# A change to a kernel

A Trainium2 kernel in Tile for eight cores. Each change is traced through the code before it is run; then its result is given, and at the end why.

## The inputs

From the reference program:

~~~python
kernel_name = 'mk_xattn_seq_d1_seqx_r4_086c36'
~~~

The reference program's inputs, by name, type and shape, before any split over the cores:

~~~text
x: bfloat16 [8, 256, 256]
ctx_1024: bfloat16 [8, 77, 256]
L0_xattn_wq: bfloat16 [256, 256]
L0_xattn_bq: bfloat16 [256]
L0_xattn_wk: bfloat16 [256, 256]
L0_xattn_bk: bfloat16 [256]
L0_xattn_wv: bfloat16 [256, 256]
L0_xattn_bv: bfloat16 [256]
L0_xattn_wo: bfloat16 [256, 256]
L0_xattn_bo: bfloat16 [256]
L0_xattn_ln1_g: bfloat16 [256]
L0_xattn_ln1_b: bfloat16 [256]
L0_xattn_ln2_g: bfloat16 [256]
L0_xattn_ln2_b: bfloat16 [256]
L0_xattn_w1: bfloat16 [256, 1024]
L0_xattn_b1: bfloat16 [1024]
L0_xattn_w2: bfloat16 [1024, 256]
L0_xattn_b2: bfloat16 [256]
~~~

## The kernel

This version passes the check below.

~~~python
import concourse.bass as bass
import concourse.tile as tile
from concourse import mybir
from concourse.kernels.custom_comms.operand import get_peer_info
from concourse.libnrt import ArmIdentity
from concourse.masks import make_identity
BF = mybir.dt.bfloat16
F32 = mybir.dt.float32
ALU = mybir.AluOpType
ACTF = mybir.ActivationFunctionType
AX = mybir.AxisListType
ET = mybir.EngineType
POOL = mybir.EngineType.Pool
NODE = 128
SK = 77
KA = 64
KB = SK - KA
RB = 8 * KB
HD = 16
E = 256
EPS = 1e-5
P = 128
WARM = 16
def input_shard_spec():
    batch = ("core_a", "core_b", "hbm")
    return {"x": (batch, None, None), "ctx_1024": (batch, None, None)}
def kernel(tc: tile.TileContext, ins: dict, outs: list) -> None:
    nc = tc.nc
    out = outs[0]
    w = {k.replace("L0_xattn_", ""): v for k, v in ins.items()}
    V, A, G, T, S = nc.vector, nc.scalar, nc.gpsimd, nc.tensor, nc.sync
    with (
        tc.sbuf_pool(name="sb", bufs=1) as sb,
        tc.psum_pool(name="ps", bufs=1) as ps,
    ):
        y = [sb.tile([P, 8, E], BF, name=f"y{h}") for h in range(2)]
        own = [y[h][:, 0, :] for h in range(2)]
        recv = [y[h][:, 1:8, :] for h in range(2)]
        x = [sb.tile([P, E], BF, name=f"x{h}") for h in range(2)]
        ctx = sb.tile([P, E], BF, name="ctx")
        wq = sb.tile([P, 2, E], BF, name="wq")
        wk = sb.tile([P, 2, E], BF, name="wk")
        wv = sb.tile([P, 2, E], BF, name="wv")
        wo = sb.tile([P, 2, E], BF, name="wo")
        w1 = sb.tile([P, 2, 4 * E], BF, name="w1")
        w2 = sb.tile([P, 8, E], BF, name="w2")
        col = {
            k: sb.tile([P, 2], BF, name=f"c_{k}") for k in ("ln1_g", "ln1_b", "bq", "bk", "bv")
        }
        b1r = sb.tile([P, 4 * E], BF, name="b1r")
        b2b = sb.tile([P, E], BF, name="b2b")
        res = sb.tile([P, P], F32, name="res")
        bor = sb.tile([P, E], BF, name="bor")
        g2b = sb.tile([P, E], BF, name="g2b")
        b2r = sb.tile([P, E], BF, name="b2r")
        ones = sb.tile([P, P], BF, name="ones")
        ident = sb.tile([P, P], BF, name="ident")
        dmy = sb.tile([P, E], BF, name="dmy")
        mask8 = sb.tile([P, 8], BF, name="mask8")
        maskB = sb.tile([P, 8], F32, name="maskB")
        maskV = sb.tile([P, 2, 16], F32, name="maskV")
        maskK = sb.tile([P, 8, KA], BF, name="maskK")
        selA = sb.tile([P, 8, KA], BF, name="selA")
        selB = sb.tile([P, 8, KB], BF, name="selB")
        vA = sb.tile([P, 16, HD + 1], BF, name="vA")
        vB = sb.tile([P, 16, HD + 1], BF, name="vB")
        def wview(a):
            return a[:, :].rearrange("(k p) n -> p k n", p=P)
        def cview(a):
            return a[:].rearrange("(m p) -> p m", p=P)
        def loadc(eng, k):
            eng.dma_start(out=col[k][:], in_=cview(w[k]))
        mneg = sb.tile([P, 4, P], BF, name="mneg")
        region = tc.manual_schedule(engines={ET.PE, ET.DVE, ET.Activation, ET.Pool, ET.SP})
        region.__enter__()
        bank = lambda b, shape, dt, name: ps.tile(shape, dt, name=name, tag=f"b{b}", bufs=1)
        S.dma_start(out=ctx[:SK], in_=w["ctx_1024"][0])
        S.dma_start(out=x[0][:], in_=w["x"][0, 0:P, :])
        S.dma_start(out=wk[:], in_=wview(w["wk"]))
        S.dma_start(out=x[1][:], in_=w["x"][0, P : 2 * P, :])
        loadc(S, "bk")
        S.dma_start(out=wq[:], in_=wview(w["wq"]))
        loadc(S, "bq")
        S.dma_start(out=wv[:], in_=wview(w["wv"]))
        A.preload_act_table_set("natural_log_exp_and_others")
        loadc(G, "ln1_g")
        loadc(G, "ln1_b")
        V.memset(dmy[:], 0.0)
        nhalf = sb.tile([P, 1], F32, name="nhalf")
        st = sb.tile([P, 5, 9], F32, name="st")
        V.memset(st[:, :, 6:8], 0.0)
        V.memset(st[:, :, 8:9], E * EPS)
        V.memset(nhalf[:], -0.5)
        V.memset(mask8[:], 1.0)
        V.memset(maskB[:], 1.0)
        V.memset(maskV[:], 0.0)
        V.memset(maskV[0:KA, 0, 0:16:2], 1.0)
        V.memset(maskV[KA:P, 0, 1:16:2], 1.0)
        V.memset(mneg[:], 0.0)
        V.memset(ones[:], 1.0)
        V.tensor_copy(b1r[:].rearrange("p (a b) -> p a b", a=4), dmy[:].unsqueeze(1).to_broadcast([P, 4, E]))
        V.tensor_copy(bor[:], dmy[:])
        V.tensor_copy(b2r[:], dmy[:])
        def band(t, n):
            G.affine_select(
                out=t[:], in_=t[:], compare_op=ALU.is_ge, fill=0.0, base=0, pattern=[[-n, 8]], channel_multiplier=1
            )
            G.affine_select(
                out=t[:], in_=t[:], compare_op=ALU.is_ge, fill=0.0, base=n - 1, pattern=[[n, 8]], channel_multiplier=-1
            )
        band(mask8, HD)
        make_identity(nc, ident[:])
        gf = sb.tile([P, 2], F32, name="gf")
        G.tensor_copy(maskK[:], mask8[:].unsqueeze(2).to_broadcast([P, 8, KA]))
        G.tensor_copy(gf[:], col["ln1_g"][:])
        G.tensor_copy(selA[:], ident[:, :8].unsqueeze(2).to_broadcast([P, 8, KA]))
        G.tensor_copy(selB[:], ident[:, :8].unsqueeze(2).to_broadcast([P, 8, KB]))
        band(maskB, KB)
        G.memset(vA[:], 0.0)
        G.tensor_copy(vA[:, :, HD], maskV[:, 0, :])
        S.dma_start(out=bor[0:1, :], in_=w["bo"][:].unsqueeze(0))
        loadc(S, "bv")
        S.dma_start(out=b1r[0:1, :], in_=w["b1"][:].unsqueeze(0))
        S.dma_start(out=wo[:], in_=wview(w["wo"]))
        S.dma_start(out=w1[:], in_=wview(w["w1"]))
        S.dma_start(out=g2b[:], in_=w["ln2_g"][:].unsqueeze(0).to_broadcast([P, E]))
        S.dma_start(out=b2r[0:1, :], in_=w["ln2_b"][:].unsqueeze(0))
        S.dma_start(out=b2b[:], in_=w["b2"][:].unsqueeze(0).to_broadcast([P, E]))
        S.dma_start(out=w2[:], in_=wview(w["w2"]))
        dps = bank(7, [P, E], F32, "dps")
        def spin(n, c):
            for _ in range(n):
                T.matmul(dps[:, :c], dmy[:, :P], dmy[:, :c], start=True, stop=True)
        spin(15, E)
        mv = sb.tile([P, 3, 2], F32, name="mv")
        lv = sb.tile([P, 3], F32, name="lv")
        rstd = sb.tile([P, 3], F32, name="rstd")
        rows = [ctx[:SK], x[0][:], x[1][:]]
        hat = [sb.tile([P, E], BF, name=f"hat{i}") for i in range(3)]
        npart = [SK, P, P]
        tT = [[sb.tile([P, npart[i]], BF, name=f"tT{i}{k}") for k in range(2)] for i in range(3)]
        def stats(i):
            V.bn_stats(st[: npart[i], i, 0:6], rows[i])
        def aggr(i):
            n = npart[i]
            V.bn_aggr(mv[:n, i, :], st[:n, i, :])
        def rsq(i):
            n = npart[i]
            A.activation(lv[:n, i : i + 1], mv[:n, i, 1:2], ACTF.Ln)
            A.activation(rstd[:n, i : i + 1], lv[:n, i : i + 1], ACTF.Exp, scale=-0.5)
        def norm(eng, i):
            n = npart[i]
            eng.tensor_scalar(
                hat[i][:n], rows[i], mv[:n, i, 0:1], rstd[:n, i : i + 1], ALU.subtract, ALU.mult
            )
        def flip(i, tp):
            n = npart[i]
            for k in range(2):
                T.transpose(tp[k], hat[i][:n, k * P : (k + 1) * P], ident[:n, :n])
        def gain(eng, i, k, tp):
            if eng is V:
                V.tensor_scalar(
                    tT[i][k][:], tp[k], col["ln1_g"][:, k : k + 1], col["ln1_b"][:, k : k + 1], ALU.mult, ALU.add
                )
            else:
                A.activation(
                    tT[i][k][:], tp[k], ACTF.Identity, scale=gf[:, k : k + 1], bias=col["ln1_b"][:, k : k + 1]
                )
        qT = [[sb.tile([P, P], BF, name=f"qT{h}{m}") for m in range(2)] for h in range(2)]
        def project_q(h, m, qps):
            for k in range(2):
                T.matmul(qps, wq[:, k, m * P : (m + 1) * P], tT[1 + h][k][:], start=k == 0, stop=k == 1)
        def evac_q(eng, h, m, qps):
            b = col["bq"][:, m : m + 1]
            if eng is V:
                V.tensor_scalar(qT[h][m][:], qps, b, None, ALU.add)
            else:
                A.activation(qT[h][m][:], qps, ACTF.Identity, bias=b)
        stats(0)
        aggr(0)
        rsq(0)
        stats(1)
        aggr(1)
        rsq(1)
        norm(V, 0)
        tp0 = [bank(k, [P, SK], BF, f"tp0{k}")[:] for k in range(2)]
        flip(0, tp0)
        spin(2, P)
        stats(2)
        norm(V, 1)
        tp1 = [bank(2 + k, [P, P], BF, f"tp1{k}")[:] for k in range(2)]
        flip(1, tp1)
        aggr(2)
        gain(V, 0, 0, tp0)
        gain(A, 0, 1, tp0)
        rsq(2)
        kps = [bank(4 + m, [P, SK], F32, f"kps{m}") for m in range(2)]
        kT = [sb.tile([P, SK], BF, name=f"kT{m}") for m in range(2)]
        kA = [sb.tile([P, 8, KA], BF, name=f"kA{m}") for m in range(2)]
        kB = [sb.tile([P, 8, KB], BF, name=f"kB{m}") for m in range(2)]
        for m in range(2):
            for k in range(2):
                T.matmul(kps[m][:], wk[:, k, m * P : (m + 1) * P], tT[0][k][:], start=k == 0, stop=k == 1)
        gain(V, 1, 0, tp1)
        gain(A, 1, 1, tp1)
        V.tensor_scalar(kT[0][:], kps[0][:], col["bk"][:, 0:1], None, ALU.add)
        A.activation(kT[1][:], kps[1][:], ACTF.Identity, bias=col["bk"][:, 1:2])
        qps0 = [bank(6, [P, P], F32, "qps00")[:], bank(0, [P, P], F32, "qps01")[:]]
        for m in range(2):
            project_q(0, m, qps0[m])
        spin(2, P)
        def spread(eng, m, half):
            hh = slice(4 * half, 4 * half + 4)
            eng.tensor_tensor(
                kA[m][:, hh, :],
                kT[m][:, :KA].unsqueeze(1).to_broadcast([P, 4, KA]),
                maskK[:, hh, :],
                ALU.mult,
            )
        def spread_b(eng, m):
            eng.tensor_tensor(
                kB[m][:],
                kT[m][:, KA:].unsqueeze(1).to_broadcast([P, 8, KB]),
                maskK[:, :, :KB],
                ALU.mult,
            )
        norm(V, 2)
        tp2 = [bank(4 + k, [P, P], BF, f"tp2{k}")[:] for k in range(2)]
        flip(2, tp2)
        spread(V, 0, 0)
        spread_b(V, 0)
        evac_q(A, 0, 0, qps0[0])
        gain(A, 2, 1, tp2)
        evac_q(A, 0, 1, qps0[1])
        spread(V, 0, 1)
        gain(V, 2, 0, tp2)
        spread_b(V, 1)
        spread(G, 1, 0)
        spread(G, 1, 1)
        mT = [[sb.tile([P, P], BF, name=f"mT{h}{m}") for m in range(2)] for h in range(2)]
        pA = [[sb.tile([P, 4, P], BF, name=f"pA{h}{m}") for m in range(2)] for h in range(2)]
        pB = [sb.tile([P, 2, P], BF, name=f"pB{h}") for h in range(2)]
        def raw(h, m, half, b):
            hh = slice(4 * half, 4 * half + 4)
            s = bank(b, [P, 4, SK], F32, f"s{h}{m}{half}")
            T.matmul(s[:, :, :KA], qT[h][m][:], kA[m][:, hh, :], start=True, stop=False, skip_group_check=True)
            T.matmul(s[:, :, KA:], qT[h][m][:], kB[m][:, hh, :], start=False, stop=True, skip_group_check=True)
            return s
        def rowmax(h, m, half, s):
            V.tensor_reduce(
                mneg[:, 2 * h + m, 4 * half : 4 * half + 4], s[:], AX.X, ALU.max, negate=True
            )
        def flip_max(eng, h, m, b):
            mtp = bank(b, [P, P], BF, f"mtp{h}{m}")
            T.transpose(mtp[:], mneg[:, 2 * h + m, :], ident[:])
            if eng is V:
                V.tensor_copy(mT[h][m][:], mtp[:])
            else:
                A.activation(mT[h][m][:], mtp[:], ACTF.Identity)
        def scores(h, m, b, ts=range(4)):
            sT = b if 0 not in ts else bank(b, [P, 4, P], F32, f"sT{h}{m}")
            for t in ts:
                T.matmul(
                    sT[:, t, :], kA[m][:, 2 * t : 2 * t + 2, :], qT[h][m][:],
                    start=t == 0, stop=False, skip_group_check=True,
                )
            return sT
        def scores_b(h, b):
            sT = bank(b, [P, 2, P], F32, f"sTb{h}")
            for m in range(2):
                T.matmul(
                    sT[:RB, m, :], kB[m][:], qT[h][m][:], start=m == 0, stop=False, skip_group_check=True
                )
            return sT
        def shift(h, m, sT):
            for t in range(4):
                T.matmul(
                    sT[:, t, :], selA[:, 2 * t : 2 * t + 2, :], mT[h][m][:],
                    start=False, stop=t == 3, skip_group_check=True,
                )
            A.activation(pA[h][m][:], sT[:], ACTF.Exp, scale=0.25)
        def shift_mm_b(h, sT, ms=range(2)):
            for m in ms:
                T.matmul(
                    sT[:RB, m, :], selB[:], mT[h][m][:], start=False, stop=m == 1, skip_group_check=True
                )
        def expo_b(h, sT):
            A.activation(pB[h][:RB], sT[:RB], ACTF.Exp, scale=0.25)
        aps = [None, None]
        accs = [None, None]
        def residual(h, b):
            acc = bank(b, [P, 4, P], F32, f"aps{h}")
            accs[h] = acc
            aps[h] = acc[:, :2, :].rearrange("p a b -> p (a b)")
            T.matmul(aps[h], ident[:], x[h][:], start=True, stop=False, skip_group_check=True)
        def residual_v(h):
            T.matmul(aps[h], ones[:], bor[:], start=False, stop=False, skip_group_check=True)
            if h == 0:
                T.matmul(
                    aps[h], col["bv"][:, 1:2].to_broadcast([P, P]), wo[:, 1, :],
                    start=False, stop=False, skip_group_check=True,
                )
        cA = sb.tile([P, 2, 2, KA], BF, name="cA")
        cB = sb.tile([P, 2, 8, KB], BF, name="cB")
        A.activation(cA[:, 0], tT[0][0][:, :KA].unsqueeze(1).to_broadcast([P, 2, KA]), ACTF.Identity)
        A.activation(cB[:, 0], tT[0][0][:, KA:].unsqueeze(1).to_broadcast([P, 8, KB]), ACTF.Identity)
        G.tensor_copy(cA[:, 1], tT[0][1][:, :KA].unsqueeze(1).to_broadcast([P, 2, KA]))
        G.tensor_copy(cB[:, 1], tT[0][1][:, KA:].unsqueeze(1).to_broadcast([P, 8, KB]))
        for m in range(2):
            G.tensor_copy(maskV[:, 1, 8 * m : 8 * m + 8], maskB[:])
        G.tensor_copy(vB[:RB, :, HD], maskV[:RB, 1, :])
        v3 = lambda a: a.rearrange("p (a b) -> p a b", a=16)
        s0 = raw(0, 0, 0, 1)
        s1 = raw(0, 0, 1, 2)
        sT00 = scores(0, 0, 3)
        rowmax(0, 0, 0, s0)
        rowmax(0, 0, 1, s1)
        qps1 = bank(4, [P, 2, P], F32, "qps1")
        for m in range(2):
            project_q(1, m, qps1[:, m, :])
        s2 = raw(0, 1, 0, 5)
        evac_q(A, 1, 0, qps1[:, 0, :])
        evac_q(A, 1, 1, qps1[:, 1, :])
        s3 = raw(0, 1, 1, 1)
        def shift_mm(h, m, sT, ts=range(4)):
            for t in ts:
                T.matmul(
                    sT[:, t, :], selA[:, 2 * t : 2 * t + 2, :], mT[h][m][:],
                    start=False, stop=t == 3, skip_group_check=True,
                )
        def expo(h, m, sT):
            A.activation(pA[h][m][:], sT[:], ACTF.Exp, scale=0.25)
        vps = [None, None]
        def project_v(i, b):
            n, c = ((P, cA), (RB, cB))[i]
            vps[i] = bank(b, [P, E], F32, f"vps{i}")
            for k in range(2):
                T.matmul(vps[i][:n], c[:, k, :, :], wv[:, k, :], start=k == 0, stop=k == 1)
        def flip_max_pe(h, m, b):
            mtp = bank(b, [P, P], BF, f"mtp{h}{m}")
            T.transpose(mtp[:], mneg[:, 2 * h + m, :], ident[:])
            return mtp
        vall = sb.tile([P, 16, HD], BF, name="vall")
        project_v(0, 7)
        flip_max(A, 0, 0, 0)
        rowmax(0, 1, 0, s2)
        rowmax(0, 1, 1, s3)
        s4 = raw(1, 0, 0, 2)
        rowmax(1, 0, 0, s4)
        A.activation(vA[0:KA, 0:16:2, :HD], v3(vps[0][0:KA])[:, 0:16:2, :], ACTF.Identity)
        A.activation(vA[KA:P, 1:16:2, :HD], v3(vps[0][KA:P])[:, 1:16:2, :], ACTF.Identity)
        sT01 = scores(0, 1, 6, range(2))
        project_v(1, 4)
        A.activation(vall[:RB], v3(vps[1][:RB]), ACTF.Identity)
        G.tensor_tensor(
            vB[:RB, :, :HD], vall[:RB], maskV[:RB, 1, :].unsqueeze(2).to_broadcast([RB, 16, HD]), ALU.mult
        )
        s5 = raw(1, 0, 1, 5)
        shift_mm(0, 0, sT00, range(2))
        flip_max(V, 0, 1, 0)
        rowmax(1, 0, 1, s5)
        shift_mm(0, 0, sT00, range(2, 4))
        expo(0, 0, sT00)
        s6 = raw(1, 1, 0, 1)
        rowmax(1, 1, 0, s6)
        scores(0, 1, sT01, range(2, 4))
        sTb0 = scores_b(0, 7)
        shift_mm(0, 1, sT01)
        expo(0, 1, sT01)
        s7 = raw(1, 1, 1, 2)
        rowmax(1, 1, 1, s7)
        shift_mm_b(0, sTb0)
        expo_b(0, sTb0)
        flip_max(V, 1, 0, 0)
        sT10 = scores(1, 0, 3)
        sT11 = scores(1, 1, 1, range(2))
        on = [sb.tile([P, 16, HD], BF, name=f"on{h}") for h in range(2)]
        oT = [sb.tile([P, 2, P], BF, name=f"oT{h}") for h in range(2)]
        rs = [sb.tile([P, 16], F32, name=f"rs{h}") for h in range(2)]
        ops = {}
        def attend_a(h, banks):
            n = 16 // len(banks)
            ops[h] = n, [bank(b, [P, n, HD + 1], F32, f"ops{h}{b}") for b in banks]
            for m in range(2):
                for t in range(4):
                    i = 8 * m + 2 * t
                    T.matmul(
                        ops[h][1][i // n][:, i % n : i % n + 2, :], pA[h][m][:, t, :], vA[:, i : i + 2, :],
                        start=i % n == 0, stop=False, skip_group_check=True,
                    )
        def attend_b(h):
            n, o = ops[h]
            for m in range(2):
                i = 8 * m
                T.matmul(
                    o[i // n][:, i % n : i % n + 8, :], pB[h][:RB, m, :], vB[:RB, i : i + 8, :],
                    start=False, stop=i % n + 8 == n, skip_group_check=True,
                )
        def attend_norm(h):
            n, o = ops[h]
            for i, part in enumerate(o):
                V.reciprocal(rs[h][:, n * i : n * i + n], part[:, :, HD])
        def attend_scale(h):
            n, o = ops[h]
            for i, part in enumerate(o):
                c = slice(n * i, n * i + n)
                V.tensor_tensor(
                    on[h][:, c], part[:, :, :HD], rs[h][:, c].unsqueeze(2).to_broadcast([P, n, HD]), ALU.mult
                )
        def evac_o(h, k, src):
            if (h, k) == (0, 1):
                V.tensor_copy(oT[h][:, k], src)
            elif k == 1:
                A.activation(oT[h][:, k], src, ACTF.Identity, bias=col["bv"][:, k : k + 1])
            else:
                V.tensor_scalar(oT[h][:, k], src, col["bv"][:, k : k + 1], None, ALU.add)
        def flip_o_half(h, k, b):
            otp = bank(b, [P, P], BF, f"otp{h}{k}")
            T.transpose(otp[:], on[h][:, 8 * k : 8 * k + 8].rearrange("p a b -> p (a b)"), ident[:])
            evac_o(h, k, otp[:])
        def project_o(h):
            for k in range(2):
                T.matmul(aps[h], oT[h][:, k, :], wo[:, k, :], start=False, stop=k == 1, skip_group_check=True)
        mv2 = sb.tile([P, 2, 2], F32, name="mv2")
        rs2 = sb.tile([P, 2], F32, name="rs2")
        xc = [sb.tile([P, E], BF, name=f"xc{h}") for h in range(2)]
        dg = [sb.tile([P, P], BF, name=f"dg{h}") for h in range(2)]
        yT = [[sb.tile([P, P], BF, name=f"yT{h}{k}") for k in range(2)] for h in range(2)]
        hT = [sb.tile([P, 8, P], BF, name=f"hT{h}") for h in range(2)]
        def ln2(h):
            V.bn_stats(st[:, 3 + h, 0:6], aps[h])
        def ln2_var(h):
            V.bn_aggr(mv2[:, h, :], st[:, 3 + h, :])
            G.tensor_tensor(rs2[:, h : h + 1], mv2[:, h, 1:2], nhalf[:], ALU.pow)
        def ln2_center(h):
            V.scalar_tensor_tensor(xc[h][:], aps[h], mv2[:, h, 0:1], g2b[:], ALU.subtract, ALU.mult)
        def ln2_diag(h):
            V.tensor_scalar(dg[h][:], ident[:], rs2[:, h : h + 1], None, ALU.mult)
        ytp = {}
        groups = {}
        slots = {}
        def ln2_bias(h, k, b):
            if h == 0:
                ytp[h, k] = groups[1, b][0][:, 3, :]
            else:
                ytp[h, k] = bank(b, [P, P], F32, f"ytp{h}{k}")[:]
            T.matmul(
                ytp[h, k], b2r[:, k * P : (k + 1) * P], ones[:], start=h == 1, stop=False, skip_group_check=True
            )
        def flip_y(h):
            for k in range(2):
                T.matmul(
                    ytp[h, k], xc[h][:, k * P : (k + 1) * P], dg[h][:],
                    start=False, stop=True, skip_group_check=True,
                )
            V.tensor_copy(yT[h][0][:], ytp[h, 0])
            A.activation(yT[h][1][:], ytp[h, 1], ACTF.Identity)
        def ffn1_bias(h, b, ms):
            if b is None:
                groups[h, b] = accs[0], ms[0] - 2
            elif (h, b) not in groups:
                groups[h, b] = bank(b, [P, 4, P], F32, f"hp{h}{b}"), ms[0]
            hp, first = groups[h, b]
            for m in ms:
                j = m - first
                slots[h, m] = hp, j
                T.matmul(
                    hp[:, j, :], b1r[:, m * P : (m + 1) * P], ones[:],
                    start=j == 0, stop=False, skip_group_check=True,
                )
        def ffn1(h, ms):
            for m in ms:
                hp, j = slots[h, m]
                for k in range(2):
                    T.matmul(
                        hp[:, j, :], w1[:, k, m * P : (m + 1) * P], yT[h][k][:],
                        start=False, stop=k == 1, skip_group_check=True,
                    )
        def gelu(h, m, n):
            hp, j = slots[h, m]
            A.activation(hT[h][:, m : m + n, :], hp[:, j : j + n, :], ACTF.Gelu)
        def ffn2(h, ms):
            for m in ms:
                T.matmul(aps[h], hT[h][:, m, :], w2[:, m, :], start=False, stop=m == 7, skip_group_check=True)
        collective = tc.collective(
            replica_groups=[list(range(8))], shared_outs=[recv[0], recv[1]], sems=8
        )
        cc = collective.__enter__()
        stores = [
            (0, range(1, 3)),
            (0, range(3, 7)),
            (0, range(7, 8)),
            (1, range(1, 2)),
            (1, range(2, 5, 2)),
            (1, range(3, 6, 2)),
            (1, range(6, 8)),
        ]
        halves = [slice(0, P), slice(P, E)]
        whole = [slice(0, E)]
        def pieces(r, h):
            return halves if h == 1 and r not in (3,) else whole
        def exchange():
            for arm in tc.SwitchCoreId([POOL, ET.SP, ET.Activation], n=NODE):
                r = arm.logical % 8
                if r == 0:
                    cc.wait_entry_barrier(synchronizes=[recv[0], recv[1]])
                    for i, (h, cores) in enumerate(stores):
                        total = 0
                        for c in cores:
                            peer = _arm_of(arm.logical + c)
                            engines = bin(get_peer_info(peer.pa, arm.pa).peer_dma_mask).count("1")
                            total += engines * len(pieces(c, h))
                        src = recv[h][:, cores[0] - 1 : cores[-1] : cores.step, :]
                        cc.wait_inc(cc.sems[i], total, acquire=[src])
                        if cores[0] == 1:
                            src, cores = y[h][:, : cores[-1] + 1], range(cores[-1] + 1)
                        b = slice(cores[0], cores[-1] + 1, cores.step)
                        (A if cores == range(2, 5, 2) else S).dma_start(out=out[b, h * P : (h + 1) * P, :].rearrange("b p e -> p b e"), in_=src)
                else:
                    to = _arm_of(arm.logical - r)
                    info = get_peer_info(arm.pa, to.pa)
                    for h, c in [(h, c) for h in range(2) for c in pieces(r, h)]:
                        (i,) = [i for i, (hh, cores) in enumerate(stores) if hh == h and r in cores]
                        cc.remote_dma(
                            recv[h][:, r - 1, c],
                            own[h][:, c],
                            remote_sem=cc.sems[i],
                            pid=info.peer_pid,
                            routing_id=info.peer_routing_id,
                            dma_engine_mask=info.peer_dma_mask,
                            local_sem=cc.sems[-1],
                        )
                    cc.wait_inc(
                        cc.sems[-1], bin(info.peer_dma_mask).count("1") * sum(len(pieces(r, h)) for h in range(2)),
                        acquire_for_writing=[own[0], own[1]], block_collective=True,
                    )
        attend_a(0, (5, 6))
        flip_max(A, 1, 1, 4)
        shift_mm(1, 0, sT10, range(1))
        attend_b(0)
        shift_mm(1, 0, sT10, range(1, 4))
        expo(1, 0, sT10)
        attend_norm(0)
        attend_scale(0)
        scores(1, 1, sT11, range(2, 4))
        shift_mm(1, 1, sT11)
        expo(1, 1, sT11)
        sTb1 = scores_b(1, 7)
        flip_o_half(0, 0, 0)
        shift_mm_b(1, sTb1)
        expo_b(1, sTb1)
        A.preload_act_table(ACTF.Gelu)
        flip_o_half(0, 1, 2)
        residual(0, 5)
        residual_v(0)
        project_o(0)
        attend_a(1, (1,))
        attend_b(1)
        ln2(0)
        attend_norm(1)
        ln2_var(0)
        attend_scale(1)
        residual(1, 7)
        residual_v(1)
        ffn1_bias(0, 3, range(4))
        ffn1_bias(1, 4, range(3))
        ffn1_bias(1, 2, range(3, 6))
        ln2_bias(0, 0, 4)
        ln2_bias(0, 1, 2)
        ln2_center(0)
        ln2_diag(0)
        flip_o_half(1, 0, 1)
        flip_o_half(1, 1, 0)
        ffn1_bias(0, 6, range(4, 8))
        ffn1_bias(1, None, range(6, 8))
        flip_y(0)
        project_o(1)
        ln2_bias(1, 0, 0)
        ffn1(0, range(4))
        gelu(0, 0, 2)
        gelu(0, 2, 2)
        ffn1(0, range(4, 8))
        gelu(0, 4, 2)
        gelu(0, 6, 2)
        ln2(1)
        ln2_var(1)
        ln2_center(1)
        ln2_diag(1)
        ln2_bias(1, 1, 1)
        ffn2(0, range(4))
        flip_y(1)
        ffn2(0, range(4, 8))
        V.tensor_tensor(own[0], aps[0], b2b[:], ALU.add)
        V.tensor_tensor(res[:], aps[1][:, :P], b2b[:, :P], ALU.add)
        for m, n in ((0, 3), (3, 3), (6, 2)):
            ffn1(1, range(m, m + n))
            gelu(1, m, n)
        fps = bank(3, [P, P], F32, "fps")
        T.matmul(aps[1][:, P:], ident[:], b2b[:, P:], start=False, stop=False, skip_group_check=True)
        def ffn2_a(ms):
            for m in ms:
                T.matmul(fps[:], hT[1][:, m, :], w2[:, m, halves[0]], start=m == 0, stop=m == 7)
        def ffn2_b(ms):
            for m in ms:
                T.matmul(
                    aps[1][:, P:], hT[1][:, m, :], w2[:, m, halves[1]],
                    start=False, stop=m == 7, skip_group_check=True,
                )
        ffn2_a(range(3))
        ffn2_b(range(3))
        ffn2_a(range(3, 6))
        ffn2_b(range(3, 4))
        ffn2_a(range(6, 8))
        ffn2_b(range(4, 8))
        V.tensor_tensor(own[1][:, halves[0]], fps[:], res[:], ALU.add)
        A.activation(own[1][:, halves[1]], aps[1][:, P:], ACTF.Identity)
        exchange()
        collective.__exit__(None, None, None)
        region.__exit__(None, None, None)
def _arm_of(logical):
    for k in range(NODE):
        a = ArmIdentity(k, n=NODE)
        if a.logical == logical:
            return a
    raise AssertionError(logical)
~~~

## The check

Each version is built for the chip and then run in the instruction-level simulator with its race detector on. The run must end, and the outputs must be finite and agree with the reference within bounds. A version can fail by a data race, a semaphore race, a deadlock, NaN or inf, wrong values, a read of memory that it has not written, or a refusal by the build. The simulator fills memory that was never written with NaN and refuses most reads of bytes that still belong to an earlier tile. Tile gives a tile its slot at its first write; tiles of one tag take their slots in the order in which the code first writes them, while other ready work may be reordered; a deadlock over slots is found when the kernel is built. The race detector takes semaphore waits and drains, with what follows from them, as order. Queue order serves between TensorE's matmuls and transposes, except in the row-tile case below; on another engine it does not order a compute instruction's write after an earlier compute instruction's read, whatever the distance. It also counts as data races, when nothing orders them, two engines on one PSUM bank and 32-partition quadrant, reads included; two matmuls from different row tiles of one tiling mode into one bank and quadrant; and two Pool instructions in which different Q7 cores both read or both write the same 16 partitions, the cores being counted from each operand's start partition. A wait on an engine's compute instruction covers its earlier compute instructions. Most reads of SBUF or PSUM bytes last written under another tensor's name are refused, padding included.

## Change 1, to the kernel above

~~~diff
--- before.py
+++ after.py
@@ -572,9 +572,10 @@
         flip_o_half(1, 0, 1)
         flip_o_half(1, 1, 0)
         ffn1_bias(0, 6, range(4, 8))
-        ffn1_bias(1, None, range(6, 8))
+        ffn1_bias(1, None, range(6, 7))
         flip_y(0)
         project_o(1)
+        ffn1_bias(1, None, range(7, 8))
         ln2_bias(1, 0, 0)
         ffn1(0, range(4))
         gelu(0, 0, 2)
~~~

### Trace

1. The diff has one hunk, with two edits.
   - `ffn1_bias(1, None, range(6, 8))` becomes `ffn1_bias(1, None, range(6, 7))`, in place before `flip_y(0)`.
   - A second call, `ffn1_bias(1, None, range(7, 8))`, is added after `project_o(1)` and before `ln2_bias(1, 0, 0)`.
   - Both touch `accs[0]` (tile `aps0`, `[P, 4, P]` F32, tag b5, one full 2 KiB bank), `groups[1, None]`, `slots[1, 6]` and `slots[1, 7]`. No pool tag, semaphore or tile is added.

2. Operands of the moved matmul: `b1r[:, 896:1024]` and `ones[:]`. Both are SBUF bf16 filled early, `b1r` by the copy of `dmy` and then the DMA into row 0. The output is 128 fp32 columns inside one bank, so it is legal for TensorE.

3. Does the new position hurt order? The matmul still lies on the TensorE queue, after `residual(0, 5)`, whose `start=True` clears the bits of bank 5. It comes before `ffn1(1, ...)`. `project_o(1)` writes `aps[1]` in bank 7, a different bank. The vector reads of bank 5 in `ln2(0)` and `ln2_center(0)` are traced earlier, and the bank-level dependencies Tile tracks also cover the later write. Neither semaphores nor slots form a cycle: the diff touches no semaphore, no first write of a tile moves, and the moved matmul's tile `aps0` is the last one of tag b5. The move in time closes.

4. Index arithmetic in the passing code: `if b is None: groups[h, b] = accs[0], ms[0] - 2`. With `range(6, 8)`, first = 4, so m=6 gives j=2 and m=7 gives j=3. Columns 256–383 and 384–511 of the bank receive the two biases. `aps[0]` uses columns 0–255.

5. The same line after the change. The first call has ms[0]=6, first=4, m=6, j=2, so `slots[1, 6] = (accs[0], 2)`. The branch on None has no `not in groups` guard, so the second call recomputes: ms[0]=7, first=5, m=7, j=7-5=2. Hence `slots[1, 7] = (accs[0], 2)`. Both biases go to columns 256–383; `start=j == 0` is false in both. By the Trainium skill's PSUM page, a matmul without `first_mm` overwrites where the bit is clear and adds where it is set, so the second bias adds to the first.

6. The consumers on TensorE: `ffn1(1, range(6, 8))` takes hp, j from `slots`. For m=6, two matmuls add into column block 2; for m=7, two more add into block 2 as well. Block 2 ends as the sum of both pre-activations. Block 3 receives nothing.

7. The consumer on ScalarE: the loop `for m, n in ((0, 3), (3, 3), (6, 2))` ends with `gelu(1, 6, 2)`. That takes `hp, j = slots[1, 6]`, so j=2, and reads `hp[:, 2:4, :]`, columns 256–511. Does any line write columns 384–511 under `aps0`? `residual`, `residual_v`, `project_o` and `ffn2(0, ...)` all use `aps[h]`, columns 0–255. The bias and `ffn1` writes reach only block 2. No writer exists.

8. What stands in those bytes? Earlier tiles of tag b5 are `kps1` (77 fp32), `tp21` (128 bf16), `s010` and `s101` (4×77 = 308 fp32) and `ops05` (8×17 = 136 fp32). None reaches column 384. The bytes were therefore never written in this kernel; at most they are padding of the earlier tiles in that bank, which the check also refuses. The read at `gelu(1, 6, 2)` is unsupported in either view.

9. Remaining places: `groups[1, 4]` and `groups[1, 2]`, which `ln2_bias(0, ...)` uses, are untouched, and `gelu(1, 0, 3)` and `gelu(1, 3, 3)` keep their slots. The exchange is untouched.

10. Ranking. The read of block 3 is certain on every schedule and is met at `gelu(1, 6, 2)`, before any output of half 1 is stored. If the read were let through, NaN would enter `hT[1][:, 7, :]` and then `fps`; the merged block 2 would also give wrong values, but later. The forecast is a read of bytes that were never written, with NaN as the second possibility.

Verdict before the run: it reads memory that it has not written, or goes out of bounds (chance of passing: 2 in 100).

### Result

The version read memory that it had not written, or went out of bounds.

~~~text
concourse.bass_interp.WorkerFailure: Worker process crashed during simulation: 1 (exit code 1), 2 (exit code 1), 3 (exit code 1), 4 (exit code 1), 5 (exit code 1), 6 (exit code 1), 7 (exit code 1), 8 (exit code 1)
Worker 1 raised RuntimeError: Attempt to read data for psum tensor aps0_461 (id: 37) accessed memory that's partially uninitialized
(The other workers' errors are in this exception's `raised`, and on stderr.)
~~~

## Trying a fix

Step 5 found this fault. The message's psum tensor `aps0_461` is the tile behind `accs[0]`; its unwritten part is block 3, columns 384–511, which step 7's `gelu(1, 6, 2)` reads. The base must stay 4 in both calls, so that m=7 gets j=3.

~~~diff
--- before.py
+++ after.py
@@ -458,5 +458,5 @@
         def ffn1_bias(h, b, ms):
             if b is None:
-                groups[h, b] = accs[0], ms[0] - 2
+                groups[h, b] = accs[0], 4
             elif (h, b) not in groups:
                 groups[h, b] = bank(b, [P, 4, P], F32, f"hp{h}{b}"), ms[0]
~~~

With base 4 the two calls give j=2 and j=3, so both blocks receive a bias and two `ffn1` matmuls before the gelu. `start` stays false for both, and the bits of block 3 are clear since `residual(0, 5)`, so the late bias overwrites. No tile or slot is added. The remaining risk is a hidden order fault on bank 5, which looks small because Tile orders TensorE against the other engines per bank. Chance of passing: 96 in 100.

The patched version passed the check.

The pass confirms that base 4 in both calls gives m=7 its own block, and that the later bias matmul brings no race or refused read in the check; the patched version was not run on a chip. The patch cures the fault. It keeps both parts of the split and adds no wait of its own. The literal 4 fits the one group that is placed in `accs[0]`, whose first m is 6.

## Why change 1 failed

The `elif` branch of `ffn1_bias` sets its base only while `(h, b) not in groups`; the `b is None` branch has no such guard and sets it on every call. Before the change a single call with `range(6, 8)` protected these lines, because it placed both slots from one base.

The result would be wrong on a chip too. Block 2 would hold the sum of two pre-activations, since the Trainium skill's PSUM page has a matmul without `first_mm` add where the bit is set, and block 3 would be whatever PSUM held before.

The trace in hindsight. The forecast was right. Steps 5 and 7 decided it, and both hold when recounted. Step 8's widths also hold: the widest earlier use in tag b5 is 308 fp32 columns.

The result settles the doubt left in step 10, refusal of the read or NaN further on: the read itself was refused.

To carry over. When one call of a helper is split into two, check whether the helper derives a base offset from the first element of its range on every call, and recompute each slot against what the later reader spans.
